# A change to a kernel

A Trainium2 kernel in raw Bass. Each change is traced through the code before it is run; then its result is given, and at the end why.

## The inputs

From the reference program:

~~~python
kernel_name = 'mk_prb_d1_jaxref_r4_6e888b'
~~~

The reference program's inputs, by name, type and shape:

~~~text
L0_attn_x: float32 [8, 1024, 256]
L0_attn_Wq: float32 [256, 256]
L0_attn_bq: float32 [256]
L0_attn_Wk: float32 [256, 256]
L0_attn_bk: float32 [256]
L0_attn_Wv: float32 [256, 256]
L0_attn_bv: float32 [256]
L0_attn_Wo: float32 [256, 256]
L0_attn_bo: float32 [256]
L0_ffn_Wg: float32 [256, 8]
L0_ffn_W1: float32 [8, 256, 352]
L0_ffn_W2: float32 [8, 256, 352]
L0_ffn_W3: float32 [8, 352, 256]
L0_ffn_Ws1: float32 [256, 704]
L0_ffn_Ws2: float32 [256, 704]
L0_ffn_Ws3: float32 [704, 256]
~~~

## The kernel

This version passes the check below. Parts that the changes do not touch are left out, as marked.

~~~python
from contextlib import ExitStack
import numpy as np
import concourse.bass as bass
from concourse import mybir
F32 = mybir.dt.float32
F32R = mybir.dt.float32r
I32 = mybir.dt.int32
ALU = mybir.AluOpType
ACT = mybir.ActivationFunctionType
AX = mybir.AxisListType
P = 128
NB, S, D = 8, 1024, 256
N = NB * S
NH, HD = 16, 16
NE, HE = 8, 352
HC = ((0, 128), (128, 128), (256, 96))
GT = 512
NG = N // GT
NT = N // P
BT = 256
NBLK = (2 * N - NE) // BT + NE
NSLOT = NBLK * BT
NCMP = N // BT
NPAIR = NB * NH // 2
NUP = 3 * NBLK
# ... lines 26 to 40 left out
SEMS = (
    "c_ident c_bor c_w1 c_w c_ali c_r x0 x1 x2 x3 xn0 xn1 xn2 qh0 qh1 ql0 ql1 vs0 vs1 op0 op1 op2 op3 mx0 mx1 "
    "vst asd sdw asb ox0 ox1 zero wd xg0 xg1 sc0 sc1 wb0 wb1 wb2 xs0 xs1 xs2 xs3 yr0 yr1 xr0 xr1 oro ga0 ga1 ga2 ga3 res "
    "xt qkmm vmm mxmm mrt smm pv rtmm sct gmm up down sdn "
    "wsplh woh xh qkh vev mrev exp acc1 rte wsh sch sg hh yev och "
    "wspll bq wol st ag ve norm xl qkl mxred m16 rcp rt rtm rtd rtw rts rtp rtc wslv scl hf hl ocl s1 gf fin "
# ... lines 47 to 50 left out
        self.e, self.sem, self.seen = e, sem, {}
    def wait_ge(self, name, value):
        if value > self.seen.get(name, 0):
            self.seen[name] = value
            self.e.wait_ge(self.sem[name], value)
class Order:
    def run(self):
# ... lines 58 to 74 left out
        for g in range(NG):
            if g + 3 < NG:
                self.stats(g + 3, 0)
            if g + 2 < NG:
                self.norm(g + 2, 0)
            if 0 < g and g + 1 < NG:
                self.columns(g + 1)
            self.pad(g + 1)
            for o in range(8):
# ... lines 84 to 89 left out
                if o == 1 and g + 2 < NG:
                    self.norm(g + 2, 1)
                if o == 3 and g + 3 < NG:
                    self.stats(g + 3, 1)
                if o == 3:
                    self.store_qk(g)
                if g >= FIRST and o in UNITS and n < AHEAD:
                    self.max_unit(n, 7)
                    n += 1
            self.finish_v(g)
            if 0 <= g - V_AT < 2:
                self.load_v(0, g - V_AT)
                self.spread_v(0, g - V_AT)
            if n >= 32 and not rows0:
                self.max_rows(0, 7)
                rows0 = True
            for r in range(2):
                if 0 <= g - PAIR_AT[r] < 2:
                    for i in range(2):
                        self.load_pair(r, 2 * (g - PAIR_AT[r]) + i)
        self.begin_heads()
        while n < AHEAD:
            self.max_unit(n)
            n += 1
        for r in (2, 3):
            for i in range(4):
                self.load_pair(r, i)
        for s in range(8 * NPAIR):
            n = self.attention(s, n)
# ... lines 119 to 124 stand in the diff
        for s in range(8 * NPAIR, 8 * NPAIR + 2):
            n = self.attention(s, n)
        self.block_up(0, 0)
        self.split_block(1, 0)
        for b in range(NBLK):
            if b:
                self.block_up(b, 0)
            if b < NBLK - 1:
                self.slot_columns(b + 1)
            self.block_up(b, 1)
            if b == 0:
                self.heads(NPAIR - 1, 1)
            if b:
                self.block_down(b - 1)
# ... lines 139 to 150 stand in the diff
                self.load_o(0)
                self.load_res(0)
        self.shared_up(0, 0, 0)
        self.block_down(NBLK - 1)
        for i in range(3):
            self.split_block(NBLK + 1, i)
        for j in range(4):
            self.gather_rows(0, j)
        for g in range(NG + 1):
            if 0 < g < NG:
                self.shared_up(g, 0, 0)
            if g >= 1:
                self.shared_down(g - 1)
            if g < NG:
                self.shared_up(g, 0, 1)
                self.o_columns(g)
                self.shared_up(g, 0, 2)
            if 1 <= g < NG:
                self.load_res(g)
                for j in range(4):
                    self.gather_rows(g, j)
            if g < NG:
                if g + 1 < NG:
                    self.load_o(g + 1)
                self.shared_up(g, 1, 0)
                if g + 1 < NG:
                    self.group_columns(g + 1)
                self.shared_up(g, 1, 1)
                self.shared_up(g, 1, 2)
                if g + 2 < NG:
                    self.load_rows(g + 2)
        self.end()
    def attention(self, s, n):
        r, kc = divmod(s, 8)
        if s % 2 == 0:
            i = v = 0
            for c in ORDER_AT_2 if kc == 2 else ORDER:
                if c == "S":
                    if r < NPAIR:
                        self.scores(r, kc + i // 4, i % 2, i // 2 % 2)
                    i += 1
                elif c == "u":
                    if n < 32 * NPAIR:
                        self.max_unit(n)
                        n += 1
                else:
                    if v == 1 and kc == 4 and r + 1 < NPAIR:
# ... lines 198 to 209 left out
        if SCAT_AT <= r < SCAT_AT + NG:
            self.scatter_rows(r - SCAT_AT, kc, 16 * r + 2 * kc)
        if kc == 7 and SCAT_AT - 1 <= r < SCAT_AT + NG - 1:
            self.load_group(r - SCAT_AT + 1)
        if r % 8 in (2, 3) and r < NPAIR - 8:
# ... lines 215 to 221 left out
    def next_pair(self, r):
        if r >= 1:
            self.heads(r - 1, 0)
        for i in range(4):
            if 1 <= r and r + 3 < NPAIR:
# ... lines 227 to 240 left out
    def max_unit(self, n, bank=None): pass
    def max_rows(self, r, bank=None): pass
# ... lines 243 to 254 left out
    def gather_weights(self, b): pass
    def load_slots(self, b): pass
# ... lines 257 to 269 left out
class Ring(Order):
# ... lines 271 to 273 left out
    def max_unit(self, n, bank=None):
        if bank is None:
            self.turns.append(("max", n))
# ... lines 277 to 283 left out
def up_index(g, x, hc):
    return NUP + 6 * g + 3 * x + hc
def build(nc, t, out):
    ctx = ExitStack()
    with ctx:
        sem = {n: ctx.enter_context(nc.semaphore("s_" + n)) for n in SEMS}
        def sbuf(stack, name, shape, dt=F32):
            return stack.enter_context(nc.sbuf_tensor(name, shape, dt))
        def dram(name, shape):
            return nc.dram_tensor(name, shape, F32).ap()
        ps = ctx.enter_context(nc.psum_tensor("ps", [P, 8, 512], F32))
# ... lines 295 to 302 left out
        OTd = dram("OTd", [NPAIR, P, GT])
        Sd = dram("Sd", [2, 4 * GT])
        x_v = t["x"].rearrange("b s d -> (b s) d").rearrange("(g j p) d -> g p j d", p=P, j=4)
        out_v = out.rearrange("b s d -> (b s) d").rearrange("(g j p) d -> g p j d", p=P, j=4)
# ... lines 307 to 313 left out
        WoH, WoL = (sbuf(ctx, n, [P, 2, D], F32R) for n in ("WoH", "WoL"))
        bor = sbuf(ctx, "bor", [P, D])
        Lg = sbuf(ctx, "Lg", [P, NT, NE])
        prob = sbuf(ctx, "prob", [P, 2, NT])
# ... lines 318 to 328 left out
        VB = sbuf(ctx, "VB", [P, 8 * S])
# ... lines 330 to 370 left out
        C = ExitStack()
        OH, OL = (sbuf(C, n, [P, 2, GT], F32R) for n in ("OH", "OL"))
# ... lines 373 to 375 left out
        gath = sbuf(C, "gath", [P, 4, 2, D])
# ... lines 377 to 387 left out
        yr = VB[:, 3072:5120].rearrange("p (b j d) -> p b j d", b=2, j=4)
        xres = VB[:, 5120:6144].rearrange("p (j d) -> p j d", j=4)
        ring = Ring()
        def pt(n):
            s = n % NPT
            return pta[:, s, :] if s < NPT // 2 else ptb[:, s - NPT // 2, :]
        def xslot(b):
            return xr[:, b // 2 % 2, 2 * (b % 2):2 * (b % 2) + 2, :]
        def over_tiles(a):
            return a.rearrange("p (u e) -> p u e", u=1).broadcast_to([P, NT, NE])
        def over_experts(a):
            return a.rearrange("p (n u) -> p n u", u=1).broadcast_to([P, NT, NE])
        def projections_over(w):
            w.wait_ge("lgc", NG)
            w.wait_ge("vmm", 4 * NG)
            w.wait_ge("wol", 1)
            for k in range(2):
                w.wait_ge(f"qh{k}", 16 * NG // 2)
                w.wait_ge(f"ql{k}", 16 * NG // 2)
                w.wait_ge(f"vs{k}", 16 * NG // 2)
            for k in range(3):
                w.wait_ge(f"xn{k}", 16 * len(range(k, NG, 3)))
        def attention_over(w):
            for k in range(2):
                w.wait_ge(f"ox{k}", 16 * NPAIR // 2)
            w.wait_ge("acc1", NPAIR)
            w.wait_ge("vcp", 2 * NB)
        class Tensor(Order):
            def __init__(self, e):
# ... lines 417 to 428 stand in the diff
                return self.e.transpose(o, in_, ident[:, :])
            def columns(self, g):
                w = self.w
                b = 2 * (g % 2)
                w.wait_ge("c_ident", 16)
                w.wait_ge("norm", 2 * g + 2)
                w.wait_ge("xh", g - 1)
                w.wait_ge("xl", g - 1)
                for c in range(2):
                    for j in range(4):
                        last = self.turn(ps[:, b + c, j * P:(j + 1) * P], xn[:, g % 3, j, c * P:(c + 1) * P])
                last.then_inc(sem["xt"], 1)
            def project_bank(self, i):
                g, o = divmod(i - 3, 8)
                if i >= 3 and o < 4:
                    self.w.wait_ge("qkh", 4 * g + o + 1)
                    self.w.wait_ge("qkl", 4 * g + o + 1)
                elif i >= 3:
                    self.w.wait_ge("vev", 4 * g + o - 3)
                return 4 + i % 3
            def project_qk(self, g, o):
                k, c0 = g % 2, (o % 2) * P
                self.w.wait_ge("xh", g + 1)
                self.w.wait_ge("xl", g + 1)
                self.w.wait_ge("wspll", 3)
                bank = self.project_bank(8 * g + o)
                self.mm3(ps[:, bank, :], [(Wqk["h"][:, o // 2, c, c0:c0 + P], Wqk["l"][:, o // 2, c, c0:c0 + P],
                                           XH[:, k, c, :], XL[:, k, c, :]) for c in range(2)]).then_inc(sem["qkmm"], 1)
            def project_v(self, g, j):
                k = g % 2
                bank = self.project_bank(8 * g + 4 + j)
                self.mm3(ps[:, bank, 0:D + NE], [(XH[:, k, c, j * P:(j + 1) * P], XL[:, k, c, j * P:(j + 1) * P],
                                                  Wv["h"][:, c, :], Wv["l"][:, c, :])
                                                 for c in range(2)]).then_inc(sem["vmm"], 1)
            def ring_bank(self, what, i):
# ... lines 464 to 470 left out
                else:
                    self.w.wait_ge("vev", 4 * NG)
                    self.w.wait_ge("mxred", i)
                return 5 + at % 3
            def max_unit(self, n, bank=None):
# ... lines 476 to 485 left out
                self.mm(ps[:, bank, :], QO[h0:h0 + KMAX, k, i * P:(i + 1) * P],
                        KO[h0:h0 + KMAX, k, half * GT:(half + 1) * GT], True, True).then_inc(sem["mxmm"], 1)
            def max_rows(self, r, bank=None):
# ... lines 489 to 495 left out
                self.turn(ps[0:32, bank, 0:P],
                          mneg[:, r % 2, :, :, :].rearrange("p h l i -> p (h l i)")).then_inc(sem["mrt"], 1)
            def scores(self, r, kc, hh, half):
# ... lines 499 to 502 left out
                if n < 2:
                    self.w.wait_ge("xh", NG)
                    self.w.wait_ge("xl", NG)
                self.w.wait_ge("exp", n - 1)
                if kc == 5 and half == 0 and hh == 1:
                    self.w.wait_ge("mrev", min(r + 2, NPAIR))
                q = self.mm(ps[:, bank, :], KO[h0:h0 + KEXP, k, kc * P:(kc + 1) * P],
# ... lines 510 to 512 left out
            def values(self, r, kc, q):
                b, j = divmod(r, NH // 2)
                n, at = 16 * r + 2 * kc, slice(q * 256, q * 256 + 256)
                self.w.wait_ge("exp", n + 2)
                self.w.wait_ge("vcp", 2 * b + 2)
                if kc == 0:
                    self.w.wait_ge("acc1", r)
                    self.w.wait_ge("vev", 4 * NG)
                for hh in range(2):
                    for half in range(2):
                        g4 = 2 * hh + half
                        done = self.mm(ps[32 * g4:32 * g4 + 32, 4, at],
# ... lines 525 to 528 left out
            def route(self, i):
# ... lines 530 to 536 left out
                self.mm(ps[:, b0, :], tri[:, :], flat, True, True)
                b1 = self.ring_bank("count", 1)
                self.mm(ps[:, b1, :], onesm[:, :], flat, True, True).then_inc(sem["rtmm"], 1)
            def slot_columns(self, b):
                k = b % 2
                self.w.wait_ge(f"xs{b % 4}", 16 * (b // 4 + 1))
                if b < 2:
                    self.w.wait_ge("exp", 16 * NPAIR)
                self.w.wait_ge("sch", b - 1)
                self.w.wait_ge("scl", b - 1)
                for c in range(2):
                    for j in range(2):
                        q = self.turn(ps[:, k, (2 * c + j) * P:(2 * c + j + 1) * P], xslot(b)[:, j, c * P:(c + 1) * P])
# ... lines 550 to 553 left out
            def block_up(self, b, hc):
# ... lines 555 to 562 left out
                if n < 4:
                    self.w.wait_ge("exp", 16 * NPAIR)
                    self.w.wait_ge("acc1", NPAIR)
                    self.w.wait_ge("mxred", 32 * NPAIR)
                self.w.wait_ge("hf", n - 3)
                self.mm3(ps[0:hn, bank, 0:BT], self.operands(xh, xl, wt, h0, hn))
                self.mm3(ps[0:hn, bank, BT:2 * BT], self.operands(xh, xl, wt, W2_AT + h0, hn)).then_inc(sem["up"], 1)
            def block_down(self, b):
                bank, wt = 6 + b % 2, WB[b % 3]
                self.w.wait_ge("wslv", 2 * b + 2)
                if b < 2:
                    self.w.wait_ge("mxred", 32 * NPAIR)
                self.w.wait_ge("yev", b - 1)
                for j in range(2):
                    ks = []
                    for hc in range(3):
                        n, hn, a = 3 * b + hc, HC[hc][1], W3_AT + hc * D
                        self.w.wait_ge("hh", n + 1)
                        self.w.wait_ge("hl", n + 1)
                        ks.append((HH[0:hn, n % 8, j * P:(j + 1) * P], HL[0:hn, n % 8, j * P:(j + 1) * P],
                                   wt[0:hn, a:a + D], wt[0:hn, RAW + a:RAW + a + D]))
                    q = self.mm3(ps[:, bank, j * D:(j + 1) * D], ks)
                q.then_inc(sem["down"], 1)
            def group_columns(self, g):
                b = NBLK + g
                self.w.wait_ge(f"xr{b % 2}", 16 * (g // 2 + 1))
                self.w.wait_ge("sch", b)
                self.w.wait_ge("scl", b)
                self.w.wait_ge("och", g)
                self.w.wait_ge("ocl", g)
                for c in range(2):
                    for j in range(4):
                        q = self.turn(ps[:, c, j * P:(j + 1) * P], xr[:, b % 2, j, c * P:(c + 1) * P])
                q.then_inc(sem["sct"], 1)
            def shared_up(self, g, x, hc):
                h0, hn = HC[hc]
                n = up_index(g, x, hc)
                k, wt = (NBLK + g) % 2, WB[(NBLK + x) % 3]
                banks = 2 + 2 * (n % 2), 3 + 2 * (n % 2)
                self.w.wait_ge("sch", NBLK + g + 1)
                self.w.wait_ge("scl", NBLK + g + 1)
                self.w.wait_ge("wslp", NBLK + x + 1)
                self.w.wait_ge("wslv", 2 * (NBLK + x) + 1)
                self.w.wait_ge("hf", NUP)
                self.w.wait_ge("sg", n - 1)
                self.mm3(ps[0:hn, banks[0], :], self.operands(CH[:, k, :, :], CL[:, k, :, :], wt, h0, hn)
                         ).then_inc(sem["gmm"], 1)
                self.w.wait_ge("hf", n - 1)
                self.mm3(ps[0:hn, banks[1], :], self.operands(CH[:, k, :, :], CL[:, k, :, :], wt, W2_AT + h0, hn)
                         ).then_inc(sem["up"], 1)
# ... lines 613 to 621 stand in the diff
                    for x in range(2):
                        wt = WB[(NBLK + x) % 3]
                        for hc in range(3):
                            n, hn, a = up_index(g, x, hc), HC[hc][1], W3_AT + hc * D
                            self.w.wait_ge("hh", n + 1)
# ... lines 627 to 636 stand in the diff
            def begin(self):
                e = self.e
                e.dma_start(Wst[:, 0, :, :], rows(t["Wq"])).then_inc(sem["c_w1"], 16)
                e.dma_start(Wst[:, 1, :, :], rows(t["Wk"])).then_inc(sem["c_w1"], 16)
                e.dma_start(Wvst[:, :, 0:D], rows(t["Wv"])).then_inc(sem["c_w1"], 16)
                e.dma_start(Wvst[:, :, D:D + NE], rows(t["Wg"])).then_inc(sem["c_w1"], 16)
            def split_weights(self):
                e = self.e
                self.w.wait_ge("c_w1", 64)
                e.activation(Wqk["h"][:, 0, :, :], Wst[:, 0, :, :], ACT.Copy, scale=SCALE).then_inc(sem["wsplh"], 1)
                e.copy(Wqk["h"][:, 1, :, :], Wst[:, 1, :, :]).then_inc(sem["wsplh"], 1)
                e.copy(Wv["h"][:, :, :], Wvst[:, :, :]).then_inc(sem["wsplh"], 1)
            def split_wo(self):
                self.w.wait_ge("c_w", 64)
                self.e.copy(WoH[:, :, :], Wost).then_inc(sem["woh"], 1)
            def columns(self, g):
                b = 2 * (g % 2)
                self.w.wait_ge("vmm", 4 * (g - 1))
                self.w.wait_ge("xt", g + 1)
                self.e.copy(XH[:, g % 2, :, :], ps[:, b:b + 2, :]).then_inc(sem["xh"], 1)
            def project_qk(self, g, o):
                k, bank = g % 2, 4 + (8 * g + o) % 3
                self.w.wait_ge("bq", 1)
                self.w.wait_ge("wol", 1)
                self.w.wait_ge(f"qh{k}", 16 * (g // 2))
                self.w.wait_ge(f"ql{k}", 16 * (g // 2))
                self.w.wait_ge("qkmm", 4 * g + o + 1)
                self.e.activation(qkH[:, k, o, :], ps[:, bank, :], ACT.Identity,
                                  bias=bqk[:, o:o + 1]).then_inc(sem["qkh"], 1)
            def project_v(self, g, j):
# ... lines 667 to 669 left out
                self.e.copy(vs[:, k, j, :], ps[:, bank, 0:D + NE]).then_inc(sem["vev"], 1)
            def max_rows(self, r, bank=None):
# ... lines 672 to 674 left out
                self.e.copy(mT[:, r % 2, :], ps[0:32, bank, 0:P]).then_inc(sem["mrev"], 1)
            def scores(self, r, kc, hh, half):
# ... lines 677 to 684 left out
                self.e.activation(pt(n), ps[:, b:b + 2, :], ACT.Exp).then_inc(sem["exp"], 1)
            def values(self, r, kc, q):
                if kc == 7 and q:
# ... lines 688 to 690 left out
                    self.e.copy(accs[:, r % 2, :], ps[:, 4, :]).then_inc(sem["acc1"], 1)
# ... lines 692 to 695 left out
            def split_block(self, b, i):
# ... lines 697 to 701 left out
                if b in (1, 2):
                    self.w.wait_ge("acc1", NPAIR)
                    self.w.wait_ge("zero", 16 * NBLK)
                    self.w.wait_ge("wd", 80 * (NE + 2))
                self.e.copy(WB[b % 3][:, lo:hi], WR[b % 3][:, lo:hi]).then_inc(sem["wsh"], 1)
            def slot_columns(self, b):
                k = b % 2
                self.w.wait_ge("up", 3 * (b - 1))
                self.w.wait_ge("sct", b + 1)
                self.e.copy(CH[:, k, :, 0:BT], ps[:, k, :].rearrange("p (c n) -> p c n", c=2)).then_inc(sem["sch"], 1)
            def block_up(self, b, hc):
                hn, n = HC[hc][1], 3 * b + hc
                s, k, bank = n % 8, n % 4, 2 + n % 4
                self.w.wait_ge("hf", n - 3)
                self.w.wait_ge("up", n + 1)
                self.e.activation(sgq[0:hn, k, :], ps[0:hn, bank, 0:BT], ACT.Silu).then_inc(sem["sg"], 1)
                if b or hc:
                    self.split_block(b + 1, hc)
                self.w.wait_ge("down", (n - 8) // 3 + 1)
                self.w.wait_ge("hf", n + 1)
                self.e.copy(HH[0:hn, s, 0:BT], hfq[0:hn, k, :]).then_inc(sem["hh"], 1)
            def block_down(self, b):
                k, bank = b % 2, 6 + b % 2
                self.w.wait_ge(f"yr{k}", 16 * (b // 2))
                self.w.wait_ge("down", b + 1)
                self.e.copy(yr[:, k, 0:2, :].rearrange("p j d -> p (j d)"), ps[:, bank, :]).then_inc(sem["yev"], 1)
            def group_columns(self, g):
                b = NBLK + g
                self.w.wait_ge("up", NUP + 6 * (g - 1) if g > 1 else 3 * (b - 1))
# ... lines 731 to 737 stand in the diff
                hn, n = HC[hc][1], up_index(g, x, hc)
                s, k = n % 8, n % 2
                self.w.wait_ge("hf", max(n - 1, NUP))
# ... lines 741 to 747 stand in the diff
                self.e.copy(HH[0:hn, s, :], hf[0:hn, k, :]).then_inc(sem["hh"], 1)
        class Vector(Order):
            def __init__(self, e):
                self.e, self.w = e, Turn(e, sem)
                self.routing = self.route_tokens()
            def stats(self, g, half):
                e, k = self.e, g % 2
                self.w.wait_ge(f"x{g % 4}", 16 * (g // 4 + 1))
                for j in (2 * half, 2 * half + 1):
                    q = e.bn_stats(stats[:, k, j, :], xt[:, g % 4, j, :])
                q.then_inc(sem["st"], 1)
                if half:
                    self.w.wait_ge("st", 2 * g + 2)
                    for j in range(4):
                        q = e.bn_aggr(mv[:, k, j, :], stats[:, k, j, :])
                    q.then_inc(sem["ag"], 1)
                    self.w.wait_ge("ag", g + 1)
                    e.tensor_scalar(veps[:, k, :], mv[:, k, :, 1], EPS, None, ALU.add).then_inc(sem["ve"], 1)
            def split_weights(self):
                e = self.e
                self.w.wait_ge("wsplh", 1)
                e.scalar_tensor_tensor(Wqk["l"][:, 0, :, :], Wst[:, 0, :, :], SCALE, Wqk["h"][:, 0, :, :].bitcast(F32),
                                       ALU.mult, ALU.subtract).then_inc(sem["wspll"], 1)
                self.w.wait_ge("wsplh", 2)
                e.tensor_tensor(Wqk["l"][:, 1, :, :], Wst[:, 1, :, :], Wqk["h"][:, 1, :, :].bitcast(F32),
                                ALU.subtract).then_inc(sem["wspll"], 1)
                self.w.wait_ge("wsplh", 3)
                e.tensor_tensor(Wv["l"][:, :, :], Wvst[:, :, :], Wv["h"][:, :, :].bitcast(F32),
                                ALU.subtract).then_inc(sem["wspll"], 1)
            def split_wo(self):
                e = self.e
                self.w.wait_ge("c_w", 64)
                e.tensor_scalar(bqk[:, 0:2], bqk[:, 0:2], SCALE, None, ALU.mult).then_inc(sem["bq"], 1)
                self.w.wait_ge("woh", 1)
                e.tensor_tensor(WoL[:, :, :], Wost, WoH[:, :, :].bitcast(F32), ALU.subtract).then_inc(sem["wol"], 1)
            def norm(self, g, half):
# ... lines 784 to 787 left out
                for j in (2 * half, 2 * half + 1):
                    q = self.e.tensor_scalar(xn[:, n, j, :], xt[:, g % 4, j, :], mv[:, k, j, 0:1],
                                             rstd[:, k, j:j + 1], ALU.subtract, ALU.mult)
                q.then_inc(sem["norm"], 1)
            def columns(self, g):
# ... lines 793 to 795 left out
                self.e.tensor_tensor(XL[:, k, :, :], ps[:, b:b + 2, :], XH[:, k, :, :].bitcast(F32),
                                     ALU.subtract).then_inc(sem["xl"], 1)
            def project_qk(self, g, o):
# ... lines 799 to 802 left out
                self.e.scalar_tensor_tensor(qkL[:, k, o, :], ps[:, bank, :], bqk[:, o:o + 1],
                                            qkH[:, k, o, :].bitcast(F32), ALU.add, ALU.subtract
                                            ).then_inc(sem["qkl"], 1)
            def max_unit(self, n, bank=None):
# ... lines 807 to 811 left out
                e.reduce_max(mx[:, k2, hh, i, half:half + 1], ps[:, bank, :], AX.X).then_inc(sem["mxred"], 1)
# ... lines 813 to 826 left out
            def first_of(self, best, one_hot, logits):
# ... lines 828 to 832 left out
                self.chain(e.tensor_tensor(rt["t"][:, :, :], rt["eq"][:, :, :], over_tiles(crow[:, 0:8]), ALU.mult))
# ... lines 834 to 837 left out
            def route_tokens(self):
# ... lines 839 to 843 left out
                chain(e.scalar_tensor_tensor(rt["pa"][:, :, :], rt["o1"][:, :, :], -3.0e38, Lg[:, :, :],
                                             ALU.mult, ALU.add))
# ... lines 846 to 850 left out
                e.tensor_tensor(rt["eq"][:, :, :], rt["o1"][:, :, :], rt["o2"][:, :, :], ALU.add
# ... lines 852 to 854 left out
                chain(e.tensor_scalar(rs["r"][:, :], rs["s"][:, :], 1.0, None, ALU.add))
                yield
                chain(e.reciprocal(prob[:, 0, :], rs["r"][:, :]))
                yield
                e.tensor_tensor(prob[:, 1, :], rs["s"][:, :], prob[:, 0, :], ALU.mult).then_inc(sem["rtp"], 1)
                b0 = ps[:, ring.bank("count", 0), :].rearrange("p (n e) -> p n e", e=NE)
                b1 = ps[:, ring.bank("count", 1), :].rearrange("p (n e) -> p n e", e=NE)
# ... lines 862 to 868 left out
                while sh < NT:
                    chain(e.tensor_copy(b[:, 0:sh, :], a[:, 0:sh, :]))
                    yield
                    chain(e.tensor_tensor(b[:, sh:NT, :], a[:, sh:NT, :], a[:, 0:NT - sh, :], ALU.add))
# ... lines 873 to 880 left out
                chain(e.tensor_reduce(cnt["nb"][:, :], cmpn[:, :, :], AX.X, ALU.add))
# ... lines 882 to 886 left out
                while sh < NE:
                    chain(e.tensor_copy(ib[:, 0:sh], ia[:, 0:sh]))
                    yield
                    chain(e.tensor_tensor(ib[:, sh:NE], ia[:, sh:NE], ia[:, 0:NE - sh], ALU.add))
# ... lines 891 to 900 left out
                chain(e.tensor_reduce(bex[:, :], cmpb[:, :, :], AX.X, ALU.add))
                yield
                chain(e.tensor_scalar(bex[:, :], bex[:, :], float(NE - 1), float(P), ALU.min, ALU.mult))
                yield
                e.tensor_scalar(widx[:, :], bex[:, :], crow[:, 8 + NCMP + NBLK:9 + NCMP + NBLK], None, ALU.add
                                ).then_inc(sem["rtw"], 1)
                w.wait_ge("rtc", 2)
                chain(e.tensor_tensor(b[:, :, :], a[:, :, :], rt["rk"][:, :, :], ALU.add))
                yield
                chain(e.scalar_tensor_tensor(b[:, :, :], over_tiles(cnt["base"][:, :]), float(BT), b[:, :, :],
                                             ALU.mult, ALU.add))
                yield
                for i, one_hot in enumerate((rt["o1"], rt["o2"])):
                    best = rs["m1"] if i == 0 else rs["m2"]
                    chain(e.tensor_tensor(rt["t"][:, :, :], b[:, :, :], one_hot[:, :, :], ALU.mult))
                    yield
                    chain(e.tensor_reduce(best[:, :], rt["t"][:, :, :], AX.X, ALU.add))
# ... lines 918 to 923 left out
                lo, hi = PIECES[i]
                wt = WB[b % 3]
                self.w.wait_ge("wsh", 3 * b + i + 1)
                self.e.tensor_tensor(wt[:, RAW + lo:RAW + hi], WR[b % 3][:, lo:hi], wt[:, lo:hi].bitcast(F32),
                                     ALU.subtract).then_inc(sem["wslv"], 1)
            def slot_columns(self, b):
                k = b % 2
                self.w.wait_ge("up", 3 * (b - 1))
                self.w.wait_ge("sch", b + 1)
                self.e.tensor_tensor(CL[:, k, :, 0:BT], ps[:, k, :].rearrange("p (c n) -> p c n", c=2),
                                     CH[:, k, :, 0:BT].bitcast(F32), ALU.subtract).then_inc(sem["scl"], 1)
            def block_up(self, b, hc):
                e = self.e
                hn, n = HC[hc][1], 3 * b + hc
                s, k, bank = n % 8, n % 4, 2 + n % 4
                self.w.wait_ge("hh", n - 3)
                self.w.wait_ge("hl", n - 3)
                self.w.wait_ge("sg", n + 1)
                e.tensor_tensor(hfq[0:hn, k, :], ps[0:hn, bank, BT:2 * BT], sgq[0:hn, k, :], ALU.mult
                                ).then_inc(sem["hf"], 1)
                if b or hc:
                    self.split_block(b + 1, hc)
                self.w.wait_ge("hh", n + 1)
                e.tensor_tensor(HL[0:hn, s, 0:BT], hfq[0:hn, k, :], HH[0:hn, s, 0:BT].bitcast(F32),
                                ALU.subtract).then_inc(sem["hl"], 1)
            def group_columns(self, g):
                b = NBLK + g
                self.w.wait_ge("up", NUP + 6 * (g - 1) if g > 1 else 3 * (b - 1))
                self.w.wait_ge("sch", b + 1)
# ... lines 953 to 959 stand in the diff
            def shared_up(self, g, x, hc):
                e = self.e
                hn, n = HC[hc][1], up_index(g, x, hc)
                s, k = n % 8, n % 2
                self.w.wait_ge("hh", max(n - 1, NUP))
                self.w.wait_ge("hl", max(n - 1, NUP))
                self.w.wait_ge("up", n + 1)
                self.w.wait_ge("sg", n + 1)
                e.tensor_tensor(hf[0:hn, k, :], ps[0:hn, 3 + 2 * (n % 2), :], sg[0:hn, k, :], ALU.mult
                                ).then_inc(sem["hf"], 1)
                self.w.wait_ge("hh", n + 1)
                e.tensor_tensor(HL[0:hn, s, :], hf[0:hn, k, :], HH[0:hn, s, :].bitcast(F32),
# ... lines 972 to 995 stand in the diff
            def begin(self):
                self.e.memset(nhalf[:, :], -0.5).then_inc(sem["nhalf"], 1)
                self.e.dma_start(Alid[:, :, :, :], t["c_alibi"]).then_inc(sem["c_ali"], 16)
            def stats(self, g, half):
                if half:
                    k = g % 2
                    self.w.wait_ge("nhalf", 1)
                    self.w.wait_ge("pad", min(g - 1, 4))
                    self.w.wait_ge("ve", g + 1)
                    self.e.tensor_tensor(rstd[:, k, :], veps[:, k, :], nhalf[:, :], ALU.pow).then_inc(sem["rstd"], 1)
            def pad(self, i):
                e = self.e
                if i < 4:
                    self.w.wait_ge("rstd", i + 2)
                    self.w.wait_ge("vad", i - 1)
                    self.w.wait_ge("pad", i)
                if i < 2:
                    e.memset(OPS[64 * i + 32:64 * i + 64, 0:8 * S].bitcast(F32), 1.0).then_inc(sem["pad"], 1)
                elif i == 2:
                    e.memset(VB[:, :], 0.0).then_inc(sem["pad"], 1)
                elif i == 3:
                    e.memset(vb.rearrange("p b c (h d) -> p (b c) h d", d=32)[:, :, :, HD:HD + 1], 1.0
                             ).then_inc(sem["pad"], 1)
            def finish_v(self, g):
                e, k = self.e, g % 2
                self.w.wait_ge("vad", g)
                self.w.wait_ge("pad", min(g + 2, 4))
                self.w.wait_ge("vev", 4 * g + 4)
                e.tensor_copy(Lg[:, 4 * g:4 * g + 4, :], vs[:, k, :, D:D + NE]).then_inc(sem["lgc"], 1)
                self.w.wait_ge("c_w", 64)
                e.tensor_tensor(vs[:, k, :, 0:D], vs[:, k, :, 0:D],
                                bvr[:, :].rearrange("p (u d) -> p u d", u=1).broadcast_to([P, 4, D]), ALU.add
# ... lines 1028 to 1047 left out
            def max_unit(self, n, bank=None):
# ... lines 1049 to 1051 left out
                if u == 31:
                    self.w.wait_ge("m16", r + 1)
                    e.tensor_scalar(m16[:, k2, :, :], m16[:, k2, :, :], -1.0, None, ALU.mult).then_inc(sem["mng"], 1)
# ... lines 1055 to 1060 left out
            def heads(self, r, i):
# ... lines 1062 to 1064 left out
                self.e.tensor_tensor(accs[:, r % 2, :], accs[:, r % 2, :], asum[:, :], ALU.mult
# ... lines 1066 to 1102 left out
            def gather_weights(self, b):
                k = b % 3
                if b < NBLK:
                    self.w.wait_ge("rtw", 1)
                    self.w.wait_ge("wd", 80 * (NE + 2))
                    self.w.wait_ge("wslp", b - 2)
                    self.w.wait_ge("wslv", 2 * (b - 2))
                    self.e.indirect_dma_start(WR[k][:, :], None, Wd[:, :],
                                              bass.IndirectOffsetOnAxis(ap=widx[:, b:b + 1], axis=0)
                                              ).then_inc(sem[f"wb{k}"], 16)
                else:
                    e0 = (NE + b - NBLK) * P
                    self.w.wait_ge("wslp", b - 2)
                    self.w.wait_ge("wslv", 2 * (b - 2))
                    self.e.dma_start(WR[k][:, :], Wd[e0:e0 + P, :]).then_inc(sem[f"wb{k}"], 16)
            def split_block(self, b, i):
                if b > NBLK + 1 or i != 0:
                    return
                lo, hi = PIECES[0]
                wt = WB[b % 3]
                self.w.wait_ge("wsh", 3 * b + 1)
                self.e.tensor_tensor(wt[:, RAW + lo:RAW + hi], WR[b % 3][:, lo:hi], wt[:, lo:hi].bitcast(F32),
                                     ALU.subtract).then_inc(sem["wslp"], 1)
            def block_up(self, b, hc):
                if b or hc:
                    self.split_block(b + 1, hc)
            def gather_rows(self, g, j):
                i = 4 * g + j
                self.w.wait_ge("yr0", 16 * ((NBLK + 1) // 2))
                self.w.wait_ge("yr1", 16 * (NBLK // 2))
                self.w.wait_ge("rtp", 1)
                self.w.wait_ge("gf", i - 3)
                if i == 0:
                    attention_over(self.w)
                for c in range(2):
                    self.e.indirect_dma_start(gath[:, j, c, :], None, Ys[:, :],
                                              bass.IndirectOffsetOnAxis(ap=slot[:, c, i:i + 1], axis=0)
                                              ).then_inc(sem[f"ga{j}"], 16)
            def shared_down(self, g):
# ... lines 1142 to 1147 stand in the diff
                    self.w.wait_ge("gf", 4 * g + 4)
                    self.w.wait_ge("xb", g + 1)
                    e.tensor_tensor(yr[:, k, :, :], yr[:, k, :, :], xres, ALU.add).then_inc(sem["ya"], 1)
        class Sync(Order):
            def __init__(self, e):
                self.e, self.w = e, Turn(e, sem)
            def load_x(self, g):
                self.w.wait_ge("norm", 2 * (g - 3))
                self.e.dma_start(xt[:, g % 4, :, :], x_v[g]).then_inc(sem[f"x{g % 4}"], 16)
            def begin(self):
                e = self.e
                e.dma_start(ident[:, :], t["c_ident"]).then_inc(sem["c_ident"], 16)
                e.dma_start(bor[:, :], t["bo"].rearrange("(a n) -> a n", a=1).broadcast_to([P, D])
                            ).then_inc(sem["c_bor"], 16)
                self.load_x(0)
                e.dma_start(Wost, rows(t["Wo"])).then_inc(sem["c_w"], 16)
                e.dma_start(bqk[:, 0:2], t["bq"].rearrange("(m p) -> p m", p=P), allow_slow_non_contiguous=True
                            ).then_inc(sem["c_w"], 16)
                e.dma_start(bqk[:, 2:4], t["bk"].rearrange("(m p) -> p m", p=P), allow_slow_non_contiguous=True
                            ).then_inc(sem["c_w"], 16)
                e.dma_start(bvr[:, :], t["bv"].rearrange("(a n) -> a n", a=1).broadcast_to([P, D])
                            ).then_inc(sem["c_w"], 16)
                for g in range(1, 4):
                    self.load_x(g)
            def norm(self, g, half):
                if half:
                    self.w.wait_ge("norm", 2 * g + 2)
                    self.e.dma_start(xn_v[g], xn[:, g % 3, :, :]).then_inc(sem[f"xn{g % 3}"], 16)
                    if g + 4 < NG:
                        self.load_x(g + 4)
            def store_qk(self, g):
                k = g % 2
                at = slice(g * GT, (g + 1) * GT)
# ... lines 1181 to 1190 left out
            def load_pair(self, r, i):
                b, j = divmod(r, NH // 2)
                k = r % 4
                at = slice(b * S, (b + 1) * S)
# ... lines 1195 to 1232 left out
                                ).then_inc(sem["asb"], 16)
                else:
                    self.w.wait_ge("nrm", r + 1)
                    e.dma_start(OTd[r], accs[:, k, :]).then_inc(sem[f"ox{k}"], 16)
            def load_slots(self, b):
                self.w.wait_ge("zero", 16 * NBLK)
                for k in range(2):
                    self.w.wait_ge(f"sc{k}", 64 * NG)
                self.w.wait_ge("sct", b - 3)
                self.e.dma_start(xslot(b), xs_v[b]).then_inc(sem[f"xs{b % 4}"], 16)
            def block_down(self, b):
                k = b % 2
                self.w.wait_ge("yev", b + 1)
                self.e.dma_start(ys_v[b], yr[:, k, 0:2, :]).then_inc(sem[f"yr{k}"], 16)
            def load_rows(self, g):
                k = (NBLK + g) % 2
                self.w.wait_ge("sct", NBLK + g - 1 if g >= 2 else NBLK)
                self.e.dma_start(xr[:, k, :, :], xn_v[g]).then_inc(sem[f"xr{k}"], 16)
            def load_o(self, g):
                attention_over(self.w)
                self.w.wait_ge("och", g)
                self.w.wait_ge("ocl", g)
                for c in range(2):
                    self.e.dma_start(orow[:, c, :], otd_v[g // 2, c, g % 2, :, 0:HD, :]).then_inc(sem["oro"], 16)
            def load_res(self, g):
                self.w.wait_ge("acc1", NPAIR)
                self.w.wait_ge("ya", g)
                self.e.dma_start(xres, x_v[g]).then_inc(sem["res"], 16)
            def shared_down(self, g):
# ... lines 1262 to 1273 stand in the diff
            Tensor(e).run()
        @block.vector
        def _(e):
            Vector(e).run()
        @block.scalar
        def _(e):
            Scalar(e).run()
        @block.gpsimd
        def _(e):
            Pool(e).run()
        @block.sync
        def _(e):
            Sync(e).run()
def constants():
    slopes = (1.0 / 2.0 ** (np.arange(NH, dtype=np.float32) / NH)).astype(np.float32)
    k = np.arange(S, dtype=np.float32) - (S - 1)
    alibi = np.stack([slopes[:, None] * k[None, :], slopes[:, None] * -k[None, :]]).astype(np.float32)
    first = (alibi.view(np.uint32) & np.uint32(0xFFFFF000)).view(np.float32)
    alibi = np.stack([first, alibi - first], axis=2)
    tri = np.triu(np.ones((P, P), np.float32), 1)
    row = np.concatenate([8.0 - np.arange(8), float(BT) * np.arange(NCMP), np.arange(NBLK), [0.0]]).astype(np.float32)
    row = np.tile(row[None, :], (P, 1))
    row[:, -1] = np.arange(P)
    return {"c_ident": np.eye(P, dtype=np.float32), "c_alibi": alibi, "c_tri": tri, "c_row": row}
_NAMES = {"L0_attn_x": "x", "L0_attn_Wq": "Wq", "L0_attn_bq": "bq", "L0_attn_Wk": "Wk", "L0_attn_bk": "bk",
          "L0_attn_Wv": "Wv", "L0_attn_bv": "bv", "L0_attn_Wo": "Wo", "L0_attn_bo": "bo", "L0_ffn_Wg": "Wg",
          "L0_ffn_W1": "W1", "L0_ffn_W2": "W2", "L0_ffn_W3": "W3", "L0_ffn_Ws1": "Ws1", "L0_ffn_Ws2": "Ws2",
          "L0_ffn_Ws3": "Ws3"}
def kernel(**inputs):
# ... lines 1303 to 1315 left out
~~~

## The check

Each version is built for the chip and then run in the instruction-level simulator with its race detector on. The run must end, and the outputs must be finite and agree with the reference within bounds. A version can fail by a data race, a semaphore race, a deadlock, NaN or inf, wrong values, a read of memory that it has not written, or a refusal by the build. The simulator fills memory that was never written with NaN and refuses most reads of bytes that still belong to an earlier tile. The race detector takes semaphore waits and drains, with what follows from them, as order. Queue order serves between TensorE's matmuls and transposes, except in the row-tile case below; on another engine it does not order a compute instruction's write after an earlier compute instruction's read, whatever the distance. It also counts as data races, when nothing orders them, two engines on one PSUM bank and 32-partition quadrant, reads included; two matmuls from different row tiles of one tiling mode into one bank and quadrant; and two Pool instructions in which different Q7 cores both read or both write the same 16 partitions, the cores being counted from each operand's start partition. A wait on an engine's compute instruction covers its earlier compute instructions. Most reads of SBUF or PSUM bytes last written under another tensor's name are refused, padding included.

## Change 1, to the kernel above

~~~diff
--- before.py
+++ after.py
@@ -119,6 +119,8 @@
             if s % 8 == 0 and NPAIR - 5 <= s // 8 < NPAIR - 2:
                 self.gather_weights(s // 8 - NPAIR + 5)
                 self.load_slots(s // 8 - NPAIR + 5)
+            if s == 8 * NPAIR - 8:
+                self.load_slots(3)
             if s >= 8 * NPAIR - 8 and s % 8 in (2, 4, 6):
                 self.split_block(0, s % 8 // 2 - 1)
         self.slot_columns(0)
@@ -139,12 +141,12 @@
             if b == NBLK - 1:
                 self.group_columns(0)
             self.block_up(b, 2)
+            if b + 3 <= NBLK + 1:
+                self.gather_weights(b + 3)
+            if b + 4 < NBLK:
+                self.load_slots(b + 4)
             if b < 2:
                 self.heads(NPAIR - 1, b + 2)
-            if b + 3 <= NBLK + 1:
-                self.gather_weights(b + 3)
-            if b + 3 < NBLK:
-                self.load_slots(b + 3)
             if b == NBLK - 2:
                 self.load_rows(0)
                 self.load_rows(1)
@@ -417,12 +419,12 @@
                 self.e, self.w = e, Turn(e, sem)
             def mm(self, o, l, r, start, stop):
                 return self.e.matmul(o, l, r, start=start, stop=stop)
-            def mm3(self, o, ks):
+            def mm3(self, o, ks, start=True, stop=True):
                 n = 3 * len(ks)
                 i = 0
                 for lh, ll, rh, rl in ks:
                     for l, r in ((ll, rh), (lh, rl), (lh, rh)):
-                        last = self.mm(o, l, r, i == 0, i == n - 1)
+                        last = self.mm(o, l, r, start and i == 0, stop and i == n - 1)
                         i += 1
                 return last
             def turn(self, o, in_):
@@ -613,9 +615,14 @@
             def shared_down(self, g):
                 self.w.wait_ge("wslv", 2 * (NBLK + 2))
                 self.w.wait_ge("yev", NBLK)
-                self.w.wait_ge("s1", g)
+                self.w.wait_ge("s1", 4 * g)
                 self.w.wait_ge("och", g + 1)
                 self.w.wait_ge("ocl", g + 1)
+                for j in range(4):
+                    col = slice(j * P, (j + 1) * P)
+                    self.mm3(ps[:, 6 + j // 2, (j % 2) * D:(j % 2) * D + D],
+                             [(OH[:, c, col], OL[:, c, col], WoH[:, c, :], WoL[:, c, :]) for c in range(2)],
+                             j % 2 == 0, False)
                 for j in range(4):
                     col = slice(j * P, (j + 1) * P)
                     ks = []
@@ -627,10 +634,8 @@
                             self.w.wait_ge("hl", n + 1)
                             ks.append((HH[0:hn, n % 8, col], HL[0:hn, n % 8, col],
                                        wt[0:hn, a:a + D], wt[0:hn, RAW + a:RAW + a + D]))
-                    for c in range(2):
-                        ks.append((OH[:, c, col], OL[:, c, col], WoH[:, c, :], WoL[:, c, :]))
-                    q = self.mm3(ps[:, 6 + j // 2, (j % 2) * D:(j % 2) * D + D], ks)
-                q.then_inc(sem["sdn"], 1)
+                    self.mm3(ps[:, 6 + j // 2, (j % 2) * D:(j % 2) * D + D], ks, False, j % 2 == 1
+                             ).then_inc(sem["sdn"], 1)
         class Scalar(Order):
             def __init__(self, e):
                 self.e, self.w = e, Turn(e, sem)
@@ -731,7 +736,7 @@
                 self.w.wait_ge("sct", b + 1)
                 self.e.copy(CH[:, b % 2, :, :], ps[:, 0:2, :]).then_inc(sem["sch"], 1)
             def o_columns(self, g):
-                self.w.wait_ge("sdn", g)
+                self.w.wait_ge("sdn", 4 * g)
                 self.w.wait_ge("oro", 32 * (g + 1))
                 self.e.copy(OH[:, :, :], orow[:, :, :]).then_inc(sem["och"], 1)
             def shared_up(self, g, x, hc):
@@ -741,7 +746,7 @@
                 self.w.wait_ge("gmm", n - NUP + 1)
                 self.e.activation(sg[0:hn, k, :], ps[0:hn, 2 + 2 * (n % 2), :], ACT.Silu).then_inc(sem["sg"], 1)
                 if n - 8 >= NUP:
-                    self.w.wait_ge("sdn", (n - 8 - NUP) // 6 + 1)
+                    self.w.wait_ge("sdn", 4 * ((n - 8 - NUP) // 6 + 1))
                 else:
                     self.w.wait_ge("down", (n - 8) // 3 + 1)
                 self.w.wait_ge("hf", n + 1)
@@ -953,7 +958,7 @@
                 self.e.tensor_tensor(CL[:, b % 2, :, :], ps[:, 0:2, :], CH[:, b % 2, :, :].bitcast(F32),
                                      ALU.subtract).then_inc(sem["scl"], 1)
             def o_columns(self, g):
-                self.w.wait_ge("sdn", g)
+                self.w.wait_ge("sdn", 4 * g)
                 self.w.wait_ge("och", g + 1)
                 self.e.tensor_tensor(OL[:, :, :], orow[:, :, :], OH[:, :, :].bitcast(F32),
                                      ALU.subtract).then_inc(sem["ocl"], 1)
@@ -972,24 +977,28 @@
                                 ALU.subtract).then_inc(sem["hl"], 1)
             def shared_down(self, g):
                 e, k = self.e, g % 2
-                self.w.wait_ge("sdn", g + 1)
                 self.w.wait_ge(f"yr{k}", 16 * ((NBLK + 1 - k) // 2 + g // 2))
                 self.w.wait_ge("rtp", 1)
                 for j in range(4):
                     i = 4 * g + j
+                    self.w.wait_ge("sdn", i + 1)
                     self.w.wait_ge(f"ga{j}", 32 * (g + 1))
-                    q = e.scalar_tensor_tensor(yr[:, k, j, :], gath[:, j, 0, :], prob[:, 0, i:i + 1],
-                                               ps[:, 6 + j // 2, (j % 2) * D:(j % 2) * D + D], ALU.mult, ALU.add)
-                q.then_inc(sem["s1"], 1)
-                self.w.wait_ge("s1", g + 1)
-                for j in range(4):
-                    i = 4 * g + j
-                    e.scalar_tensor_tensor(yr[:, k, j, :], gath[:, j, 1, :], prob[:, 1, i:i + 1], yr[:, k, j, :],
-                                           ALU.mult, ALU.add).then_inc(sem["gf"], 1)
+                    e.scalar_tensor_tensor(yr[:, k, j, :], gath[:, j, 0, :], prob[:, 0, i:i + 1],
+                                           ps[:, 6 + j // 2, (j % 2) * D:(j % 2) * D + D], ALU.mult, ALU.add
+                                           ).then_inc(sem["s1"], 1)
+                    if j:
+                        self.second(g, j - 1)
+                self.second(g, 3)
                 if g == NG - 1:
-                    self.w.wait_ge("gf", 4 * NG)
                     self.w.wait_ge("xb", g + 1)
-                    e.tensor_tensor(yr[:, k, :, :], yr[:, k, :, :], xres, ALU.add).then_inc(sem["fin"], 1)
+                    for j in range(4):
+                        self.w.wait_ge("gf", 4 * g + j + 1)
+                        e.tensor_tensor(yr[:, k, j, :], yr[:, k, j, :], xres[:, j, :], ALU.add).then_inc(sem["fin"], 1)
+            def second(self, g, j):
+                i, k = 4 * g + j, g % 2
+                self.w.wait_ge("s1", i + 1)
+                self.e.scalar_tensor_tensor(yr[:, k, j, :], gath[:, j, 1, :], prob[:, 1, i:i + 1], yr[:, k, j, :],
+                                            ALU.mult, ALU.add).then_inc(sem["gf"], 1)
         class Pool(Order):
             def __init__(self, e):
                 self.e, self.w = e, Turn(e, sem)
@@ -1142,6 +1151,7 @@
                 e, k = self.e, g % 2
                 self.w.wait_ge("c_bor", 16)
                 self.w.wait_ge("res", 16 * (g + 1))
+                self.w.wait_ge("hl", up_index(g + 1, 0, 0))
                 e.tensor_tensor(xres, xres, bor[:, :].rearrange("p (u d) -> p u d", u=1).broadcast_to([P, 4, D]),
                                 ALU.add).then_inc(sem["xb"], 1)
                 if g < NG - 1:
@@ -1262,12 +1272,14 @@
                 k = g % 2
                 if g < NG - 1:
                     self.w.wait_ge("ya", g + 1)
+                    self.e.dma_start(out_v[g], yr[:, k, :, :]).then_inc(sem[f"yr{k}"], 16)
                 else:
-                    self.w.wait_ge("fin", 1)
-                self.e.dma_start(out_v[g], yr[:, k, :, :]).then_inc(sem[f"yr{k}"], 16)
+                    for j in range(4):
+                        self.w.wait_ge("fin", j + 1)
+                        self.e.dma_start(out_v[g][:, j, :], yr[:, k, j, :]).then_inc(sem[f"yr{k}"], 16)
             def end(self):
                 self.w.wait_ge("yr0", 16 * ((NBLK + 1) // 2 + NG // 2))
-                self.w.wait_ge("yr1", 16 * (NBLK // 2 + NG // 2))
+                self.w.wait_ge("yr1", 16 * (NBLK // 2 + NG // 2 + 3))
         block = ctx.enter_context(nc.Block())
         @block.tensor
         def _(e):
~~~

### Trace

1. The diff, hunk by hunk.
- `run`, attention loop: adds `load_slots(3)` at s = 8·NPAIR − 8; touches `xslot(3)`, `xs3`.
- `run`, block loop: `load_slots(b + 4)` replaces `b + 3`; `gather_weights` and `load_slots` move ahead of `heads`.
- `mm3`: gains `start` and `stop` arguments.
- Tensor `shared_down`: Wo matmuls go first into banks 6 and 7, `start` only for even j; down matmuls follow without `start`; `sdn` increments per j; the `s1` wait becomes 4g.
- Scalar and Vector `o_columns`, Scalar `shared_up`: `sdn` waits multiplied by 4.
- Vector `shared_down`: per-j wait on `sdn`, per-j `s1`, new `second`, per-j `fin`.
- Pool `shared_down`: new wait on `hl`.
- Sync: four output DMAs for the last group on `yr{k}`; `end` waits for three more on `yr1`.

2. Constants: N = 8192, NG = 16, NBLK = (16384 − 8) // 256 + 8 = 63 + 8 = 71, NUP = 213, NPAIR = 64, D = 256. In `ps[:, 6 + j // 2, (j % 2) * D:(j % 2) * D + D]`, j = 0 is bank 6 columns 0:256, j = 1 bank 6 columns 256:512, j = 2 and 3 the same halves of bank 7. All cover 128 partitions, so all four quadrants.

3. Accumulation flags. Does the split group lose its Wo part? j = 0 opens with `start`, clearing the bits of bank 6. j = 1 has none, finds its columns clear, overwrites once and then adds. j = 2 and 3 repeat this in bank 7. The later down matmuls have `start=False` and add where the bits are set. The Trainium skill, PSUM — Partial Sum Buffer, gives this idiom for groups on disjoint columns, and states that the last-matmul flag has no effect on hardware. The sums are right; the Trainium skill does not say how a builder treats the moved `stop`.

4. Who reads banks 6 and 7, and after what? TensorE's second loop issues, per j, six entries of `ks`, 18 matmuls, the last with `.then_inc(sem["sdn"], 1)`. For g = 0, `sdn` reaches 1 after j = 0, 2 after j = 1, 3 after j = 2, 4 after j = 3. VectorE waits `self.w.wait_ge("sdn", i + 1)` with `i = 4 * g + j`, then reads `ps[:, 6 + j // 2, ...]`.
- j = 0: waits for 1, reads bank 6 columns 0:256.
- j = 1: waits for 2, reads bank 6 columns 256:512.
- j = 2: waits for 3, reads bank 7 columns 0:256.
- j = 3: waits for 4, reads bank 7 columns 256:512.

5. Is VectorE's j = 0 read ordered against TensorE's j = 1 matmuls into bank 6? Those increment `sdn` to 2, and the read waits only for 1. The other waits in front of the read are `yr0`, `rtp` and `ga0`, none of which follow from this group's matmuls. In the other direction, TensorE's waits before the j = 1 down matmuls are `s1` ≥ 4g = 0 and `hh`/`hl` for n = 213..218, all produced before VectorE's `shared_down(0)`. The read signals `s1` = 1, which TensorE first needs at g = 1 through `s1` ≥ 4. The removed line `self.w.wait_ge("sdn", g + 1)` used to cover all four j, since only the last matmul incremented. Now a TensorE write and a VectorE read stand on bank 6, all quadrants, with no order. The Trainium skill, PSUM — Partial Sum Buffer, states that disjoint columns of one bank and quadrant still collide, and the check counts this pair as a data race.

6. The same pair recurs. j = 2 waits for `sdn` ≥ 3 while the j = 3 matmuls write bank 7. At g = 8 the read with `sdn` ≥ 33 meets the matmuls that raise it to 34; at g = 15, 61 against 62. The reads for j = 1 and j = 3 are clear, since each waits for the last write into its bank. The next group's Wo matmuls wait for `s1` ≥ 4g, which covers all four reads.

7. Earlier slot loads: can they race first? `xslot(b)` is `xr[:, b // 2 % 2, 2 * (b % 2):...]`, four distinct slots for b mod 4. `load_slots(3)` at s = 504 writes `xr[:, 1, 2:4]`, waits for `zero`, `sc0`, `sc1` as loads 0 to 2 do, and `sct` ≥ 0 is skipped. The scatter counts were already met for load 0 at s // 8 = 59. In the loop, b = 0 issues load 4 into slot 0 behind `self.w.wait_ge("sct", b - 3)` = 1, the count that `slot_columns(0)` should give; its increment line is left out, though Scalar's wait `sct` ≥ b + 1 fits it. b = 66 issues load 70, waiting for 67. All 71 loads are still issued once. On `xs0`, load 4 is issued after the transposes that followed the wait for 16, so the value 16 has one source. The definition of `xr` is left out, so earlier users of `xr[:, 1, 2:4]` cannot be checked. Nothing printed fails here.

8. Does moving `heads(63, b + 2)` later deadlock? For b = 0, Sync's load 4 needs `sct` ≥ 1, from before the block loop. Pool's `gather_weights(3)` needs `wslp` ≥ 1 and `wslv` ≥ 2, from block 0's splits inside the attention loop; `gather_weights(4)` needs `wslp` ≥ 2 and `wslv` ≥ 4, from block 1's splits, finished by `block_up(0, 2)`. Those wait on `acc1`, `zero` and `wd`, not on the moved heads steps. Most of `heads` is left out; the printed waits form no cycle.

9. Scaled `sdn` waits. `o_columns(1)` waits for 4, all of `shared_down(0)`, whose matmuls read OH and OL. Scalar `shared_up` at n = 221 waits 4·(0 + 1) = 4 before rewriting HH slot 5, read by group 0. At n = 308 it waits 4·(87 // 6 + 1) = 60, given by `shared_down(14)`, already issued. Each value maps onto the old count times four.

10. Pool's new wait. `up_index(g + 1, 0, 0)` = 213 + 6(g + 1): 219 for g = 0, 309 for g = 15. `hl` totals 213 + 96 = 309, reached at VectorE's `shared_up(15, 1, 2)`, before its `shared_down(15)` waits on `xb`. The wait is met without a cycle.

11. VectorE's own chain. `second(g, j)` waits `s1` ≥ i + 1 before rereading `yr[:, k, j, :]`, and `gf` still counts four per group in j order, so Pool's `gf` ≥ 4g + 4 and `gather_rows`' `gf` ≥ i − 3 hold. For g = 15 each final add waits `gf` ≥ 61..64 and `xb` ≥ 16, and each DMA waits `fin` ≥ j + 1.

12. Final count on `yr1`: 35 block stores, groups 1..13 odd give 7, group 15 gives 4, total 46. `end` waits 16·(35 + 8 + 3) = 16·46, the full total. VectorE's wait at g = 15 is 16·(35 + 7) = 16·42, passed before any of the four DMAs can be issued, because they follow `fin`. Both agree.

13. Weighing. The slot prefetch, the reordering and the counts show no fault on printed lines; the `xr` layout, the `sct` increment and most of `heads` are unseen. The one fault found is the unordered pair of step 5, present on every schedule because no semaphore links the two accesses. The forecast is a data race on PSUM bank 6 in `shared_down(0)`: VectorE's j = 0 read against TensorE's j = 1 down matmuls.

Verdict before the run: it fails with a data race (chance of passing: 3 in 100).

### Result

The version failed with a data race.

~~~text
PsumBankConflict: PSUM bank conflict (core 0): DVE READ(ps) and the earlier PE WRITE(ps) both use PSUM bank 6, partitions 0-31, and nothing orders them: the earlier instruction is PE instruction #13419 and engine DVE is only synchronized with PE instructions through #13414.
Prior Instruction I-18210 :  PE Matmult out=[dt.float32@ps_set+3328:[[4096, 128], [1, 256]]] in=[dt.float32r@WB2_set+3840:[[4352, 128], [1, 256]], dt.float32r@OPS_set+3200:[[12288, 128], [1, 128]]] start_tensor_calc=False stop_tensor_calc=False tile_size=(128, 128) tile_position=(0, 0) 
Current Instruction I-27969 : DVE TensorScalarPtr wait:S[s_ga0]>=32 out=[dt.float32@VB_set+3072:[[8192, 128], [1, 256]]] in=[dt.float32@gath_set:[[2048, 128], [1, 256]], dt.float32@prob_set:[[128, 128], [1, 1]], dt.float32@ps_set+3072:[[4096, 128], [1, 256]]] op0=AluOpType.mult reverse0=False op1=AluOpType.add reverse1=False apply_transpose=False is_tensor_scalar_addr=False is_scalar_tensor_tensor=True is_tensor_tensor_scan=False negate_second_output=False  update:S[s_s1]++1
~~~

## Trying a fix

Step 5 found it: the PE write at ps_set+3328 is a j = 1 down matmul, #13419, in bank 6; the DVE read at ps_set+3072 is j = 0's, synchronized only through #13414. The wait must cover each bank's last write; the j = 2 read needs the same.

~~~diff
--- before.py
+++ after.py
@@ -982,5 +982,5 @@
                 for j in range(4):
                     i = 4 * g + j
-                    self.w.wait_ge("sdn", i + 1)
+                    self.w.wait_ge("sdn", i + 2 - j % 2)
                     self.w.wait_ge(f"ga{j}", 32 * (g + 1))
                     e.scalar_tensor_tensor(yr[:, k, j, :], gath[:, j, 0, :], prob[:, 0, i:i + 1],
~~~

The waits become 4g + 2 for j = 0 and 1, and 4g + 4 for j = 2 and 3, so each read follows every write into its bank. TensorE's four increments per group need no read of that same group, so no cycle arises. The next group still waits for `s1` at 4g. What remains is a fault hidden behind this one: the unseen earlier users of `xr`, the moved `stop` flags, or the last output DMAs. Chance of passing: 85 in 100.

The patched version passed the check.

The run confirms the cure: each read of `ps` in VectorE's `shared_down` now follows its group's last write into its bank, and no second fault showed; no chip ran it. It gives up the overlap of j = 0's read with j = 1's down matmuls, and of j = 2's with j = 3's, which the banks forbid. The forecast's doubts about `xr`, `stop` and the last DMAs did not come true here, though no run tested those hunks alone.

## Why change 1 failed

The deciding rule is that two engines on one PSUM bank and quadrant need an order even on disjoint columns; the check counts such a pair as a data race, and the Trainium skill, PSUM — Partial Sum Buffer, states the rule. Before the change, all four reads stood behind `self.w.wait_ge("sdn", g + 1)`, with one increment after all four j. On a chip that page reports a collision error and mostly wrong reads when the accesses overlap.

The trace in hindsight. Step 5 decided it, and its conclusion stands. Its list of TensorE's waits is short: `shared_down` also waits on `wslv`, `yev`, `och` and `ocl`, but none of these follows from the read.

The bank 7 pair of step 6 was not reported, since the run stopped at bank 6; the patched version's wait for 4g + 4 orders it. Steps 7 and 8 rested on left-out lines: the `sct` increment, the definition of `xr` and most of `heads`. The patched version keeps those edits and the moved `stop` of step 3, so these doubts close for the build and the simulator.

To carry over. When one end-of-group semaphore increment is split into per-slice increments, map each slice to its PSUM bank and check that every matmul into a bank and quadrant is ordered before or after each access that another engine makes there, whichever columns the two cover.
